# A change to a kernel

A Trainium2 kernel in raw Bass. Each change is traced through the code before it is run; then its result is given, and at the end why.

## The inputs

The reference program's inputs, by name, type and shape:

~~~text
L0_attn_x: float32 [8, 512, 128]
L0_attn_Wq: float32 [128, 128]
L0_attn_bq: float32 [128]
L0_attn_Wk: float32 [128, 128]
L0_attn_bk: float32 [128]
L0_attn_Wv: float32 [128, 128]
L0_attn_bv: float32 [128]
L0_attn_Wo: float32 [128, 128]
L0_attn_bo: float32 [128]
L0_ffn_W1: float32 [8, 128, 512]
L0_ffn_b1: float32 [8, 512]
L0_ffn_W2: float32 [8, 512, 128]
L0_ffn_b2: float32 [8, 128]
L0_ffn_Wr: float32 [128, 8]
L0_ffn_br: float32 [8]
L1_attn_Wq: float32 [128, 128]
L1_attn_Wk: float32 [128, 128]
L1_attn_Wv: float32 [128, 128]
L1_attn_Wo: float32 [128, 128]
L1_ffn_router_w: float32 [16, 128]
L1_ffn_router_b: float32 [16]
L1_ffn_w1: float32 [16, 128, 512]
L1_ffn_b1: float32 [16, 512]
L1_ffn_w2: float32 [16, 512, 128]
L1_ffn_b2: float32 [16, 128]
~~~

## The kernel

This version passes the check below. Parts that the changes do not touch are left out, as marked.

~~~python
from contextlib import ExitStack
import concourse.bass as bass
import numpy as np
from concourse import mybir
ALU = mybir.AluOpType
ACT = mybir.ActivationFunctionType
F32 = mybir.dt.float32
BF16 = mybir.dt.bfloat16
I32 = mybir.dt.int32
U32 = mybir.dt.uint32
AX_X = mybir.AxisListType.X
P = 128
D = 128
BATCHES, SEQ = 8, 512
TOKENS = BATCHES * SEQ
NT = TOKENS // P
GT = SEQ // P
NG = NT // GT
HEADS = 16
HD = D // HEADS
DFF = 512
FC = DFF // P
LN_EPS = 1e-5
CAPACITY = -(-5 * TOKENS * 2 // (4 * 16))
E0, S0 = 8, 2
E1, S1 = 16, CAPACITY // P
MOE = [dict(E=E0, S=S0, tiles=TOKENS * 2 // (S0 * P) + E0 - 1), dict(E=E1, S=S1, tiles=E1)]
assert CAPACITY == S1 * P
SLOTS = max(m["tiles"] * m["S"] * P for m in MOE)
PAIRS = 2 * TOKENS
ROW = D + 1
TAG = 65536.0
NEG = -3.0e38
WROW = FC * P + FC * D + FC + D
FFN0, ATTN, FFN1, LINATTN = range(4)
SUBLAYERS = [FFN0, ATTN, FFN0, FFN1, LINATTN, FFN1]
PARTS = 3
QK_ROWS = PARTS * PARTS * HD
STACK = 96
M_ROW = QK_ROWS
RING = 4
PAIR = 2
def constant_layout():
    at, out = 0, {}
    for name, n in [("ident", P), ("before", P), ("ones", P), ("tokid", NT), ("eoff", NT * E1),
                    ("keep", E1 * NT), ("jtab", E0 * 16), ("tiletab", MOE[0]["tiles"] * E0),
                    ("trash", SLOTS // P), ("blockmask", D), ("headmask", HEADS),
                    ("rope_c", SEQ), ("rope_s", SEQ)]:
        out[name] = (at, n)
        at += n
    return out, at
def constants():
    lay, n = constant_layout()
    c = np.zeros((P, n), np.float32)
    def put(name, v):
        a, w = lay[name]
        c[:, a:a + w] = np.broadcast_to(v, (P, w))
    p = np.arange(P)
    put("ident", np.eye(P))
    put("before", p[:, None] < p[None, :])
    put("ones", 1.0)
    put("tokid", np.arange(NT)[None, :] * P + p[:, None])
    put("eoff", np.tile(np.arange(E1) - 64.0, NT)[None, :])
    put("keep", np.tile(np.arange(NT) != 0, E1)[None, :])
    put("jtab", np.tile(np.arange(16) * S0 * P, E0)[None, :])
    put("tiletab", np.repeat(np.arange(MOE[0]["tiles"]), E0)[None, :])
    put("trash", PAIRS + np.arange(SLOTS // P)[None, :] * P + p[:, None])
    put("blockmask", (p[:, None] // HD) == (p[None, :] // HD))
# ... lines 69 to 75 stand in the diff
    return c
WEIGHTS = [("wq", D), ("wqr", D), ("wk", D), ("wkr", D), ("wv", D), ("wo", D),
           ("lq", D), ("lkv", 2 * D), ("lo", D), ("r0", E0), ("r1", E1),
           ("bq", 1), ("bqr", 1), ("bk", 1), ("bkr", 1), ("bv", D), ("bo", D),
           ("rb0", GT * E0), ("rb1", GT * E1)]
def weight_layout():
    at, out = 0, {}
    for name, n in WEIGHTS:
        out[name] = (at, n)
        at += n
    return out, at
def build(nc, x_in, cst_in, w_in, ex0_in, ex1_in, out):
    CL, CN = constant_layout()
    WL, WN = weight_layout()
    ex_in = [ex0_in, ex1_in]
    ctx = ExitStack()
    with ctx:
        def sb(name, shape, dt=F32):
            return ctx.enter_context(nc.sbuf_tensor(name, shape, dt))
        def sem(name):
            return ctx.enter_context(nc.semaphore(name))
        X = sb("X", [P, NT, D])
        CST = sb("CST", [P, CN])
        WT = sb("WT", [P, WN])
        BST = sb("BST", [P, NT, 6])
        LN = sb("LN", [P, 12, NT])
        MEAN, RSTD = LN[:, 0, :], LN[:, 1, :]
        XS = sb("XS", [P, 2, GT, D])
        XT = sb("XT", [P, 2, SEQ])
        PS = ctx.enter_context(nc.psum_tensor("PS", [P, 8 * 512], F32))
        def bank(n, a=0, b=512):
            return PS[:, 512 * n + a:512 * n + b]
        def cst(name):
            a, n = CL[name]
            return CST[:, a:a + n]
        def wt(name):
            a, n = WL[name]
            return WT[:, a:a + n]
        ident = cst("ident")
        ARENA = 162 * 256
        arena = sb("arena", [P, ARENA])
        class Carver:
            def __init__(self):
                self.at = 0
            def __call__(self, shape, dt=F32, rows=P):
                n = int(np.prod(shape)) * (2 if dt == BF16 else 4)
                assert n % 4 == 0
                n //= 4
                assert self.at + n <= ARENA, (self.at, n)
                v = arena[0:rows, self.at:self.at + n]
                self.at += n
                if dt != F32:
                    v = v.bitcast(dt)
                names = "abcde"[:len(shape)]
                if len(shape) > 1:
                    v = v.rearrange(f"p ({' '.join(names)}) -> p {' '.join(names)}",
                                    **{k: s for k, s in zip(names[:-1], shape[:-1])})
                return v
        cv = Carver()
        XR = cv([2, NT, ROW])
        LG = cv([NT, E1])
        RT = [cv([NT, E1]) for _ in range(6)]
        MB = cv([NT, E1], BF16)
        R1 = cv([20, NT])
        SLOT = cv([2, NT], U32)
        GATE = cv([2, NT])
        RE = cv([8, E0])
        ETF = cv([MOE[0]["tiles"]])
        ET = cv([MOE[0]["tiles"]], I32)
        TT = cv([MOE[0]["tiles"], E0])
        JT = cv([E0, 16])
        WE = cv([RING, WROW])
        XP = cv([RING, S1, ROW])
        XPT = cv([PAIR, S1 * P])
        HT = cv([PAIR, FC, S1 * P])
        YS = cv([RING, S1, D])
        IDF = cv([RING, 3, S1])
        ID = cv([RING, S1], U32)
        YC = cv([2, 2, GT, D])
# ... lines 155 to 160 stand in the diff
        VB = cv([2, GT, HEADS, HD + 1])
        MX = cv([2, HEADS, GT])
        NMB = cv([4 * GT], BF16)
        NMF = cv([2, 4 * GT])
        NMT = cv([P], BF16)
        OT = cv([SEQ])
# ... lines 167 to 173 stand in the diff
        QP = cv([2, PARTS, 2, SEQ], BF16)
        assert cv.at <= at_main
        cv = Carver()
        LQM = cv([2, SEQ])
        LQE = cv([2, SEQ])
        LQF = cv([2, SEQ])
        LKM = cv([2, GT, D])
        LKE = cv([2, GT, D])
        LKF = cv([2, GT, D])
        LV = cv([2, GT, D + 1])
        BD = cv([2, D + HEADS])
        LRD = cv([2, GT, HEADS])
        LDN = cv([2, GT, HEADS])
        LAO = cv([2, GT, D])
        LAT = cv([2, SEQ])
        cv = Carver()
        ZERO = cv([4 * ROW * 10])
        ones_bf = sb("ones_bf", [P, P], BF16)
# ... lines 192 to 198 stand in the diff
        s_dve, s_pool_chain = sem("dve_step"), sem("pool_step")
        s_var, s_sd = sem("variance_ready"), sem("deviation_ready")
        s_xs, s_tr, s_xt = sem("xs_ready"), sem("xs_transposed"), sem("xt_ready")
        s_row0, s_row1 = sem("rows0_copied"), sem("rows1_copied")
        s_lg, s_lgc = sem("logits_done"), sem("logits_copied")
        s_gap, s_ex = sem("score_gap_ready"), sem("gap_exp_ready")
        s_mask, s_rank = sem("chosen_ready"), sem("ranks_done")
        s_slot, s_disp = sem("slots_ready"), sem("rows_dispatched")
        s_xp = [sem(f"tile_rows_in{r}") for r in range(RING)]
        s_we = [sem(f"expert_in{r}") for r in range(RING)]
        s_xpt, s_xpc = sem("tile_transposed"), sem("tile_copied")
        s_h, s_g = sem("hidden_done"), sem("gelu_done")
        s_y, s_yc = sem("y_done"), sem("y_copied")
        s_yo = [sem(f"y_scattered{r}") for r in range(RING)]
        s_yin = [sem(f"y_gathered{u}") for u in range(2)]
        s_comb = sem("group_combined")
        s_final, s_out = sem("x_final"), sem("out_stored")
        s_proj, s_rope, s_rot = sem("projected"), sem("rope_read"), sem("qk_roped")
        s_hi, s_r1, s_mid, s_lo = sem("hi_part"), sem("rest1"), sem("mid_part"), sem("lo_part")
        s_qd = [sem(f"qk_parts_stored{u}") for u in range(2)]
        s_va, s_fill = sem("v_copied"), sem("stack_filled")
        s_vb = sem("v_batch_copied")
        s_st = [[sem(f"stack_in{u}{g}") for g in range(4)] for u in range(2)]
        s_nmi = [sem(f"max_rows_in{g}") for g in range(4)]
        s_e, s_exp = sem("scores_done"), sem("exp_done")
        s_m, s_mr = sem("max_scores_done"), sem("max_done")
        s_nmf, s_nmp, s_nmt = sem("negmax_ready"), sem("negmax_transposed"), sem("negmax_copied")
        s_av, s_ot = sem("av_done"), sem("av_copied")
        s_tp, s_td = sem("av_transposed"), sem("av_normalised")
        s_ap, s_at, s_op, s_od = sem("ao_transposed"), sem("at_copied"), sem("wo_done"), sem("residual_done")
        s_lq, s_lqm, s_lqe, s_lqf = sem("lin_q_done"), sem("lin_q_min"), sem("lin_q_exp"), sem("lin_q_ready")
        s_lk, s_lkm, s_lke, s_lkf = sem("lin_kv_done"), sem("lin_k_min"), sem("lin_k_exp"), sem("lin_k_ready")
        s_lv, s_kv, s_bd = sem("lin_v_ready"), sem("kv_done"), sem("kv_masked")
        s_ln, s_lao, s_la, s_lat = sem("lin_num_done"), sem("lin_out_ready"), sem("lin_out_t"), sem("lin_at_copied")
        s_lo2, s_lres = sem("lin_wo_done"), sem("lin_residual_done")
        block = ctx.enter_context(nc.Block())
        def ffn_of(L):
            return sum(k in (FFN0, FFN1) for k in SUBLAYERS[:L])
        FFNS = [k for k in SUBLAYERS if k in (FFN0, FFN1)]
        def moe_of(f):
            return MOE[0 if FFNS[f] == FFN0 else 1]
        TILES0 = [sum(moe_of(j)["tiles"] for j in range(f)) for f in range(len(FFNS) + 1)]
        def rounds(f, r):
            return len(range(r, moe_of(f)["tiles"], RING))
        def rounds0(f, r):
            return sum(rounds(j, r) for j in range(f))
        def scattered0(f, r):
            return sum(rounds(j, r) * moe_of(j)["S"] * 16 for j in range(f))
        class Chain:
            def __init__(self, eng, s):
                self.eng, self.s, self.n, self.base = eng, s, 0, 0
            def __call__(self, ins):
                ins.then_inc(self.s, 1)
                self.n += 1
                self.eng.wait_ge(self.s, self.base + self.n)
            def loop(self, i, k, first=0):
                self.start, self.k = self.n, k
                self.base, self.n = i * k + (self.start - first * k), 0
            def ended(self, count):
                assert self.n == self.k, (self.n, self.k)
                self.base, self.n = 0, self.start + count * self.k
        @block.sync
        def _(sp):
            sp.dma_start(X[:, :, :], x_in.rearrange("(t p) d -> p t d", p=P)).then_inc(s_x, 16)
            sp.dma_start(CST[:, :], cst_in).then_inc(s_cst, 16)
            sp.dma_start(WT[:, :], w_in).then_inc(s_wt, 16)
            sp.wait_ge(s_zero, 1)
            nclear = 0
            for a in range(0, SLOTS, P * 40):
                sp.dma_start(BUF[a:a + P * 40, :].rearrange("(p r) c -> p (r c)", p=P),
                             ZERO[:, :]).then_inc(s_cleared, 16)
                nclear += 1
            for a in range(0, PAIRS, P * 32):
                sp.dma_start(YK[a:a + P * 32, :].rearrange("(p r) c -> p (r c)", p=P),
                             ZERO[:, 0:32 * D]).then_inc(s_cleared, 16)
                nclear += 1
            sp.dma_start(ZD.rearrange("a b -> (a b)").rearrange("(a b) -> a b", a=8),
                         ZERO[0:8, 0:256].bitcast(BF16)).then_inc(s_cleared, 16)
            nclear += 1
            assert nclear * 16 == CLEARED
            def moe(L):
                f = ffn_of(L)
                m, T0 = moe_of(f), TILES0[ffn_of(L)]
                S, tiles, ex = m["S"], m["tiles"], ex_in[SUBLAYERS[L] == FFN1]
                sp.wait_ge(s_disp, 16 * 2 * NT * (f + 1))
                if S == S0:
                    sp.wait_ge(s_slot, 2 * f + 1)
                def load(i, c):
                    tau, r = i * RING + c, c % RING
                    if not (isinstance(i, int) and i == 0 and c < RING):
                        sp.wait_ge(s_yc, T0 + tau - (RING - 1))
                    sp.dma_start(XP[:, r, 0:S, :], BUF[bass.ds(tau * (S * P), S * P), :]
                                 .rearrange("(j p) c -> p j c", p=P)).then_inc(s_xp[r], 16)
                    if S == S0:
                        e = sp.value_load(ET[0:1, bass.ds(tau, 1)], min_val=0, max_val=E0 - 1)
                    else:
                        e = tau
                    sp.dma_start(WE[:, r, :], ex[bass.ds(e, 1)].rearrange("o p n -> p (o n)"))\
                      .then_inc(s_we[r], 16)
                for c in range(RING):
                    load(0, c)
                whole = tiles // RING - 1
                with sp.Fori(0, whole) as i:
                    for c in range(RING):
                        load(i, RING + c)
                for c in range(RING * (whole + 1), tiles):
                    load(0, c)
                for r in range(RING):
                    sp.wait_ge(s_yo[r], scattered0(f + 1, r))
                src = YK[0:PAIRS, :].rearrange("(k t p) c -> p k t c", k=2, p=P)
                def fetch(i, u):
                    if not (isinstance(i, int) and i == 0):
                        sp.wait_ge(s_comb, i * 2 + (f * NG + u - 1))
                    for k in range(2):
                        sp.dma_start(YC[:, u, k], src[:, k, bass.ds(i * (2 * GT) + u * GT, GT), :])\
                          .then_inc(s_yin[u], 16)
                fetch(0, 0)
                fetch(0, 1)
                with sp.Fori(1, NG // 2) as i:
# ... lines 318 to 347 stand in the diff
                        has = (i >= 0 if g == 0 else i + 1 < NG) if lo else True
                        if has and not (lo and g == 0 and i >= NG):
                            bb = i if g == 0 else i + 1
                            pp = par if g == 0 else 1 - par
                            sp.wait_ge(s_nmt, bb * 4 + gg + 1)
                            for k in range(2):
                                sp.dma_start(
                                    QS[M_ROW + k:M_ROW + k + 1, pp, 4 * gg:4 * gg + 4, :]
                                    .rearrange("o h (a t) -> o (h a) t", t=P),
                                    NMT[16 * k:16 * k + 16, :]).then_inc(s_nmi[gg], 16)
                        if (not lo) or (0 <= i and i + 2 < NG):
                            sp.wait_ge(s_e, i * 32 + 8 * g + 8)
                            load(i + 2, par, g)
                iteration(-1, 1, True, True)
                iteration(0, 0, True, True)
                with sp.Fori(0, (LOOP_HI - 3) // 2) as i:
                    iteration(i * 2 + 1, 1, False, False)
                    iteration(i * 2 + 2, 0, False, False)
                for i in range(LOOP_HI - 2, NG + 1):
                    iteration(i, i % 2, True, True)
            for L, kind in enumerate(SUBLAYERS):
                if kind in (FFN0, FFN1):
                    moe(L)
                elif kind == ATTN:
                    attention(L)
            sp.wait_ge(s_final, NG)
            sp.dma_start(out.rearrange("(t p) d -> p t d", p=P), X[:, :, :]).then_inc(s_out, 16)
            sp.wait_ge(s_out, 16)
        @block.gpsimd
        def _(pool):
            nc.gpsimd.memset(ZERO[:, :], 0.0).then_inc(s_zero, 1)
            def moe(L):
                f = ffn_of(L)
                m, T0 = moe_of(f), TILES0[ffn_of(L)]
                S, tiles = m["S"], m["tiles"]
                if f == 0:
                    pool.wait_ge(s_cleared, CLEARED)
                with pool.Fori(0, NG // 2) as i:
                    for u in range(2):
                        pool.wait_ge(s_xs, i * 2 + (NG * L + u + 1))
                        pool.tensor_copy(XR[:, 1, bass.ds(i * 2 * GT + u * GT, GT), 0:D], XS[:, u])\
                            .then_inc(s_row1, 1)
                pool.wait_ge(s_row0, NG * (f + 1))
                pool.wait_ge(s_row1, NG * (f + 1))
                pool.wait_ge(s_slot, 2 * f + 2)
                for t in range(NT):
                    for k in range(2):
                        pool.indirect_dma_start(BUF, bass.IndirectOffsetOnAxis(ap=SLOT[:, k, t:t + 1], axis=0),
                                                XR[:, k, t, :], None).then_inc(s_disp, 16)
                def scatter(i, c):
                    tau, r = i * RING + c, c % RING
                    pool.wait_ge(s_yc, T0 + tau + 1)
                    pool.nop(nofuse=True)
                    for s in range(S):
                        pool.indirect_dma_start(YK, bass.IndirectOffsetOnAxis(ap=ID[:, r, s:s + 1], axis=0),
                                                YS[:, r, s, :], None).then_inc(s_yo[r], 16)
                whole = tiles // RING
                with pool.Fori(0, whole) as i:
                    for c in range(RING):
                        scatter(i, c)
# ... lines 408 to 424 stand in the diff
                    pool.tensor_copy(VB[:, 1 - par], VA[:, bass.ds(i * GT + GT, GT)]).then_inc(s_vb, 1)
                pool.wait_ge(s_va, NG)
                values(-1, 1, False)
                values(0, 0, False)
                with pool.Fori(0, (LOOP_HI - 1) // 2) as i:
                    values(i * 2 + 1, 1, True)
                    values(i * 2 + 2, 0, True)
            for L, kind in enumerate(SUBLAYERS):
                if kind in (FFN0, FFN1):
                    moe(L)
                elif kind == ATTN:
                    attention(L)
        @block.scalar
        def _(act):
            def deviation(L):
                act.wait_ge(s_var, L + 1)
                act.activation(LN[:, 7, :], LN[:, 6, :], ACT.Sqrt).then_inc(s_sd, 1)
            def transposed_group(L, i, u):
                act.wait_ge(s_tr, i * 2 + (NG * L + u + 1))
                act.activation(XT[:, u, :], bank(u), ACT.Copy).then_inc(s_xt, 1)
            def moe(L):
                f = ffn_of(L)
                m, T0 = moe_of(f), TILES0[ffn_of(L)]
                S, tiles = m["S"], m["tiles"]
                func = ACT.Gelu_apprx_tanh if SUBLAYERS[L] == FFN0 else ACT.Gelu
                deviation(L)
                with act.Fori(0, NG // 2) as i:
                    for u in range(2):
                        transposed_group(L, i, u)
                        act.activation(XR[:, 0, bass.ds(i * 2 * GT + u * GT, GT), 0:D], XS[:, u], ACT.Copy)\
                           .then_inc(s_row0, 1)
                act.wait_ge(s_gap, f + 1)
                act.activation(R1[:, 5, :], R1[:, 4, :], ACT.Exp).then_inc(s_ex, 1)
                def gelus(i, c):
                    tau, r = i * RING + c, c % RING
                    for q in range(FC):
                        act.wait_ge(s_h, tau * FC + (T0 * FC + q + 1))
                        if q == 0 and not (isinstance(i, int) and i == 0 and c < PAIR):
                            act.wait_ge(s_y, T0 + tau - (PAIR - 1))
                        act.activation(HT[:, c % PAIR, q, 0:S * P], PS[:, 1024 * (q % 2):1024 * (q % 2) + S * P],
                                       func, bias=WE[:, r, 2 * DFF + q:2 * DFF + q + 1]).then_inc(s_g, 1)
                for c in range(RING):
                    gelus(0, c)
                whole = tiles // RING - 1
                with act.Fori(0, whole) as i:
                    for c in range(RING):
                        gelus(i, RING + c)
                for c in range(RING * (whole + 1), tiles):
                    gelus(0, c)
            def attention(L):
                deviation(L)
                def split(i, u):
# ... lines 477 to 483 stand in the diff
                split(0, 0)
                split(0, 1)
                with act.Fori(1, NG // 2) as i:
                    split(i, 0)
                    split(i, 1)
                def iteration(i, par, peeled):
                    has_m = not peeled or i + 1 < NG
                    has_e = not peeled or 0 <= i < NG
                    for s in range(HEADS):
                        g, j = s // 4, s % 4
                        if has_e:
                            exp(i, par, s, 0)
                        if j == 0 and (not peeled or 0 <= 4 * i + g - 2 < 4 * NG):
                            G = i * 4 + (g - 2)
                            act.wait_ge(s_av, G + 1)
                            if not (peeled and 4 * i + g - 2 == 0):
                                act.wait_ge(s_tp, G)
                            act.activation(OT[:, :], bank(6), ACT.Copy).then_inc(s_ot, 1)
                        if j == 3:
                            b, gg = (i, 3) if g == 0 else (i + 1, g - 1)
                            if not peeled or (0 <= b < NG):
                                act.wait_ge(s_nmp, b * 4 + gg + 1)
                                if not (peeled and b == 0 and gg == 0):
                                    bb, g2 = (b, gg - 1) if gg else (b - 1, 3)
                                    act.wait_ge(s_nmi[g2], bb * 32 + 32)
                                act.activation(NMT[0:32, :], bank(7, 0, P)[0:32, :], ACT.Copy).then_inc(s_nmt, 1)
                        if s == 8 and (not peeled or 0 <= i - 1 < NG):
                            act.wait_ge(s_ap, i)
                            act.activation(AT[:, :], bank(7), ACT.Copy).then_inc(s_at, 1)
                        if has_e:
                            exp(i, par, s, 1)
                def exp(i, par, s, w):
                    g, j = s // 4, s % 4
                    act.wait_ge(s_e, i * 32 + (2 * s + w + 1))
                    if w == 0 and j == 0 and not (isinstance(i, int) and 4 * i + g < 2):
                        act.wait_ge(s_av, i * 4 + g - 1)
                    act.activation(PT[:, g % 2, j, 2 * w:2 * w + 2, :],
                                   PS[:, 1024 * w:1024 * w + 1024].rearrange("p (a b) -> p a b", a=2),
                                   ACT.Exp, scale=float(1.0 / np.sqrt(HD))).then_inc(s_exp, 1)
                iteration(-1, 1, True)
                iteration(0, 0, True)
                with act.Fori(0, (LOOP_HI - 1) // 2) as i:
                    iteration(i * 2 + 1, 1, False)
                    iteration(i * 2 + 2, 0, False)
                for i in range(LOOP_HI, NG + 1):
                    iteration(i, i % 2, True)
            def linear(L):
                deviation(L)
                def front(i, u):
                    transposed_group(L, i, u)
                    n = i * 2 + (u + 1)
                    act.wait_ge(s_lqm, n)
                    act.activation(LQE[:, u], LQM[:, u], ACT.Exp).then_inc(s_lqe, 1)
                    act.wait_ge(s_lk, n)
                    if not (isinstance(i, int) and i == 0):
                        act.wait_ge(s_kv, n - 2)
                    act.activation(LV[:, u, :, 0:D],
                                   PS[:, 1024:2048].rearrange("p (a b) -> p a b", a=GT)[:, :, D:2 * D],
                                   ACT.Copy).then_inc(s_lv, 1)
                    act.wait_ge(s_lkm, n)
                    act.activation(LKE[:, u], LKM[:, u], ACT.Exp).then_inc(s_lke, 1)
                def back(i, u):
                    n = i * 2 + (u + 1)
                    act.wait_ge(s_la, n)
# ... lines 548 to 551 left out
                with act.Fori(0, NG // 2 - 1) as i:
# ... lines 553 to 565 left out
        def _(pe):
# ... lines 567 to 573 left out
            def moe(L):
                f = ffn_of(L)
                m, T0 = moe_of(f), TILES0[ffn_of(L)]
# ... lines 577 to 596 left out
                with pe.Fori(1, NG // 2 - 1) as i:
# ... lines 598 to 604 left out
                def turn(i, c):
# ... lines 606 to 634 left out
                turn(0, 0)
                turn(0, 1)
                hidden(0, 0)
                whole = (tiles - 2) // RING
                def steps(i):
                    for c in range(1, RING + 1):
                        turn(i, c + 1)
# ... lines 642 to 644 left out
                with pe.Fori(1, whole) as i:
                    steps(i)
                for c in range(RING * whole + 1, tiles + 1):
                    if c + 1 < tiles:
                        turn(0, c + 1)
# ... lines 650 to 652 left out
            def attention(L):
                def front(i, u):
                    pe.wait_ge(s_xt, i * 2 + (NG * L + u + 1))
                    first = isinstance(i, int) and i == 0 and u == 0
                    for n, w in enumerate(("wq", "wqr", "wk", "wkr")):
# ... lines 658 to 669 left out
                with pe.Fori(0, NG // 2 - 1) as i:
# ... lines 671 to 676 left out
                def iteration(i, par, peeled):
                    has_m = not peeled or i + 1 < NG
                    has_e = not peeled or 0 <= i < NG
                    for s in range(HEADS):
# ... lines 681 to 683 left out
                        if has_e:
                            scores(i, par, s, 0)
                        if has_m:
                            if j == 0:
                                pe.wait_ge(s_st[1 - par][g], half(i, 1, par) * LOADS)
                            maxima(i, par, s, 0)
                            maxima(i, par, s, 1)
                        if has_e:
                            scores(i, par, s, 1)
                        if has_m:
                            maxima(i, par, s, 2)
                            maxima(i, par, s, 3)
                        if not peeled or 0 <= 4 * i + g - 1 < 4 * NG:
                            weigh(i, par, g, j, peeled)
                        misc(i, par, s, peeled)
                def half(i, ahead, par):
                    if isinstance(i, int):
                        return (i + ahead) // 2 + 1
                    return HALF[0] + (1 if (par == 1 and ahead == 1) else 0)
                def scores(i, par, s, w):
                    if not (isinstance(i, int) and i == 0 and s == 0):
                        pe.wait_ge(s_exp, i * 32 + (2 * s + w - 1))
                    for k in range(2 * w, 2 * w + 2):
                        mm = pe.matmul(bank(k), KS[0:STACK, par, s, P * k:P * k + P], QS[0:STACK, par, s, :],
                                       start=True, stop=True)
                    mm.then_inc(s_e, 1)
                def maxima(i, par, s, a):
                    if not (isinstance(i, int) and i == -1 and s == 0 and a < 2):
                        pe.wait_ge(s_mr, i * 64 + (64 + 4 * s + a - 1))
                    pe.matmul(bank(4 + a % 2), QS[0:STACK, 1 - par, s, P * a:P * a + P], KS[0:STACK, 1 - par, s, :],
                              start=True, stop=True).then_inc(s_m, 1)
                def weigh(i, par, g, k, peeled):
                    gg = (g - 1) % 4
                    vpar = par if g else 1 - par
# ... lines 718 to 723 left out
                    for j in range(4):
                        h = 4 * gg + j
                        mm = pe.matmul(bank(6)[32 * j:32 * j + HD + 1, :], VB[:, vpar, k, h, :],
# ... lines 727 to 729 left out
                def misc(i, par, s, peeled):
# ... lines 731 to 776 left out
                with pe.Fori(0, (LOOP_HI - 1) // 2) as i:
# ... lines 778 to 783 left out
            def linear(L):
# ... lines 785 to 808 left out
                def b2(i, u):
                    n = i * 2 + (u + 1)
                    pe.wait_ge(s_bd, n)
                    for j in range(GT):
                        mm = pe.matmul(PS[:, 2560 + 256 * j:2560 + 256 * j + D + HEADS],
# ... lines 814 to 843 left out
                with pe.Fori(0, NG // 2 - 1) as i:
# ... lines 845 to 860 left out
        def _(dve):
            chain = Chain(dve, s_dve)
            def group_stats(t0):
                for j in range(GT):
                    ins = dve.bn_stats(BST[:, bass.ds(t0 + j, 1), :].rearrange("p a b -> p (a b)"),
                                       X[:, bass.ds(t0 + j, 1), :].rearrange("p a b -> p (a b)"))
# ... lines 867 to 887 left out
            def normalise(L, i, u, *waits):
                for s, n in waits:
                    dve.wait_ge(s, n)
                for j in range(GT):
                    t = i * (2 * GT) + (GT * u + j)
                    ins = dve.tensor_scalar(XS[:, u, j, :], X[:, bass.ds(t, 1), :].rearrange("p a b -> p (a b)"),
                                            MEAN[:, bass.ds(t, 1)], RSTD[:, bass.ds(t, 1)],
                                            ALU.subtract, ALU.mult)
                ins.then_inc(s_xs, 1)
            def moe(L):
                f = ffn_of(L)
                m, T0 = moe_of(f), TILES0[ffn_of(L)]
# ... lines 900 to 906 left out
                def scores_in(i, u):
                    dve.wait_ge(s_lg, i * 2 + (NG * f + u + 1))
                    dve.tensor_tensor(LG[:, bass.ds(i * (2 * GT) + GT * u, GT), 0:E],
# ... lines 910 to 920 left out
                with dve.Fori(0, NG // 2 - 1) as i:
# ... lines 922 to 1012 left out
                def tile_out(i, c, steps):
# ... lines 1014 to 1017 left out
                    trash = cst("trash")[:, bass.ds(tau * S, S)]
# ... lines 1019 to 1035 left out
                with dve.Fori(1, whole) as i:
# ... lines 1037 to 1046 left out
                with dve.Fori(0, NG // 2) as i:
                    chain.loop(i, 2 if last else 4)
                    for u in range(2):
                        dve.wait_ge(s_yin[u], i * 32 + 32 * (NG // 2 * f + 1))
                        t0 = i * (2 * GT) + GT * u
                        for k in range(2):
                            for j in range(GT):
                                xt = X[:, bass.ds(t0 + j, 1), :].rearrange("p a b -> p (a b)")
                                ins = dve.scalar_tensor_tensor(
                                    out=xt, in0=YC[:, u, k, j, :], scalar=GATE[:, k, bass.ds(t0 + j, 1)],
                                    in1=xt, op0=ALU.mult, op1=ALU.add)
                            if last and k == 1:
                                ins.then_inc(s_comb, 1)
                            else:
                                chain(ins)
                        if not last:
                            group_stats(t0).then_inc(s_comb, 1)
                    chain.ended(NG // 2)
                dve.wait_ge(s_comb, NG * (f + 1))
            def stats_loop():
                with dve.Fori(0, NG) as i:
# ... lines 1068 to 1070 left out
            def attention(L):
                dve.memset(VA[:, :, :, HD:HD + 1], 1.0).then_inc(s_dve, 1)
# ... lines 1073 to 1079 left out
                def rope(i, u):
                    n = i * 10 + 5 * u
                    if not (isinstance(i, int) and i == 0):
                        dve.wait_ge(s_lo, i * 2 + (u - 1))
                    for k, (b0, b1) in enumerate((("bq", "bqr"), ("bk", "bkr"))):
# ... lines 1085 to 1093 left out
                    dve.tensor_tensor(VA[:, bass.ds(i * (2 * GT) + GT * u, GT), :, 0:HD],
                                      bank(6).rearrange("p (t h d) -> p t h d", t=GT, h=HEADS),
                                      wt("bv").rearrange("p (h d) -> p h d", h=HEADS).unsqueeze(1)
                                      .to_broadcast((P, GT, HEADS, HD)), ALU.add).then_inc(s_va, 1)
# ... lines 1098 to 1106 left out
                with dve.Fori(1, NG // 2 - 1) as i:
# ... lines 1108 to 1111 left out
                def iteration(i, par, peeled, steps):
                    has_m = not peeled or i + 1 < NG
                    for s in range(HEADS):
                        g, j = s // 4, s % 4
                        if j == 2 and (not peeled or 0 <= 4 * i + g - 2 < 4 * NG):
# ... lines 1117 to 1120 left out
                            steps(dve.reciprocal(RD[:, :, :], sums[:, :, :, HD]))
                            if gg == 0 and not (peeled and 4 * i + g - 2 < 4):
                                dve.wait_ge(s_ap, i)
                            dve.tensor_tensor(AO.rearrange("p a (h d) -> p a h d", h=HEADS)[:, :, 4 * gg:4 * gg + 4, :],
                                              sums[:, :, :, 0:HD],
                                              RD.unsqueeze(3).to_broadcast((P, GT, 4, HD)), ALU.mult)\
                               .then_inc(s_td, 1)
                        if s == 12 and (not peeled or 0 <= i - 1 < NG):
                            dve.wait_ge(s_op, i)
                            xb = X[:, bass.ds(i * GT - GT, GT), :]
# ... lines 1131 to 1149 left out
                with dve.Fori(0, (LOOP_HI - 1) // 2) as i:
# ... lines 1151 to 1157 left out
            def linear(L):
# ... lines 1159 to 1179 left out
                    dve.tensor_scalar(LKM[:, u], KVb[:, :, 0:D], 0.0, None, ALU.min).then_inc(s_lkm, 1)
                    dve.wait_ge(s_lke, n)
                    dve.scalar_tensor_tensor(out=LKF[:, u], in0=KVb[:, :, 0:D], scalar=0.0, in1=LKE[:, u],
                                             op0=ALU.max, op1=ALU.add).then_inc(s_lkf, 1)
                def b1(i, u):
                    n = i * 2 + (u + 1)
                    dve.wait_ge(s_kv, n)
                    dve.tensor_tensor(BD[:, u, 0:D], bank(4, 0, D), cst("blockmask"), ALU.mult)
                    dve.tensor_scalar(BD[:, u, D:D + HEADS], cst("headmask"), bank(4, D, D + 1), None, ALU.mult)\
                       .then_inc(s_bd, 1)
                def b2(i, u, steps):
                    n = i * 2 + (u + 1)
                    num = PS[:, 2560:2560 + 256 * GT].rearrange("p (a b) -> p a b", a=GT)
                    dve.wait_ge(s_ln, n)
                    steps(dve.tensor_scalar(LDN[:, u], num[:, :, D:D + HEADS], 1e-6, None, ALU.add))
                    steps(dve.reciprocal(LRD[:, u], LDN[:, u]))
                    dve.tensor_tensor(LAO[:, u].rearrange("p a (h d) -> p a h d", h=HEADS),
                                      num[:, :, 0:D].rearrange("p a (h d) -> p a h d", h=HEADS),
                                      LRD[:, u].unsqueeze(3).to_broadcast((P, GT, HEADS, HD)), ALU.mult)\
                       .then_inc(s_lao, 1)
                def b4(i, u, steps):
                    n = i * 2 + (u + 1)
                    dve.wait_ge(s_lo2, n)
                    t0 = i * (2 * GT) + GT * u
                    xb = X[:, bass.ds(t0, GT), :]
                    dve.tensor_tensor(xb, bank(7).rearrange("p (a b) -> p a b", a=GT), xb, ALU.add)\
                       .then_inc(s_lres, 1)
                    dve.wait_ge(s_lres, n)
                    steps(group_stats(t0))
                def both(i, u, i2, u2, steps):
                    f1(i, u)
                    b1(i2, u2)
                    f2(i, u)
                    b2(i2, u2, steps)
                    f3(i, u)
                    b4(i2, u2, steps)
                f1(0, 0)
                f2(0, 0)
                f3(0, 0)
                both(0, 1, 0, 0, chain)
                with dve.Fori(0, NG // 2 - 1) as i:
                    chain.loop(i, 6)
                    both(i + 1, 0, i, 1, chain)
                    both(i + 1, 1, i + 1, 0, chain)
                    chain.ended(NG // 2 - 1)
                i = NG // 2 - 1
                b1(i, 1)
                b2(i, 1, chain)
                b4(i, 1, chain)
            dve.wait_ge(s_x, 16)
            dve.wait_ge(s_cst, 16)
            dve.wait_ge(s_wt, 16)
            dve.wait_ge(s_cleared, CLEARED)
            dve.tensor_copy(before_bf[:, :], cst("before"))
            chain(dve.tensor_copy(ones_bf[:, :], cst("ones")))
            stats_loop()
            for L, kind in enumerate(SUBLAYERS):
                finish_stats(L)
                if kind in (FFN0, FFN1):
                    moe(L)
                elif kind == ATTN:
                    attention(L)
                    stats_loop()
                else:
                    linear(L)
# ... lines 1245 to 1251 stand in the diff
    from concourse.bass_utils import run_bass_kernel_spmd as _run
    a = {k: np.asarray(v) for k, v in inputs.items()}
    turned = (np.arange(D) // HD) * HD + (np.arange(D) + HD // 2) % HD
    def column(v):
# ... lines 1256 to 1269 stand in the diff
    weights = np.ascontiguousarray(np.concatenate([parts[n] for n, _ in WEIGHTS], 1))
    def experts(w1, b1, w2, b2):
        e = w1.shape[0]
        return np.ascontiguousarray(np.concatenate([
            w1,
            w2.reshape(e, FC, P, D).transpose(0, 2, 1, 3).reshape(e, P, FC * D),
            b1.reshape(e, FC, P).transpose(0, 2, 1),
            np.broadcast_to(b2[:, None, :], (e, P, D))], 2))
    arrays = {
        "x": np.ascontiguousarray(a["L0_attn_x"].reshape(TOKENS, D)),
        "constants": constants(),
        "weights": weights,
        "experts0": experts(a["L0_ffn_W1"], a["L0_ffn_b1"], a["L0_ffn_W2"], a["L0_ffn_b2"]),
        "experts1": experts(a["L1_ffn_w1"], a["L1_ffn_b1"], a["L1_ffn_w2"], a["L1_ffn_b2"]),
    }
    nc = _bacc.Bacc("TRN2", target_bir_lowering=False, num_devices=1)
    args = [nc.dram_tensor(n, v.shape, _mybir.dt.from_np(v.dtype), kind="ExternalInput").ap()
            for n, v in arrays.items()]
    out = nc.dram_tensor("out", (TOKENS, D), F32, kind="ExternalOutput").ap()
    build(nc, *args, out)
    r = _run(nc, [arrays], core_ids=[0])
    return r.results[0]["out"].reshape(BATCHES, SEQ, D)
~~~

## The check

Each version is built for the chip and then run in the instruction-level simulator with its race detector on. The run must end, and the outputs must be finite and agree with the reference within bounds. A version can fail by a data race, a semaphore race, a deadlock, NaN or inf, wrong values, a read of memory that it has not written, or a refusal by the build. The simulator fills memory that was never written with NaN and refuses most reads of bytes that still belong to an earlier tile.

## Change 1, to the kernel above

~~~diff
--- before.py
+++ after.py
@@ -69,7 +69,7 @@
     put("headmask", (p[:, None] // HD) == np.arange(HEADS)[None, :])
     inv = (1.0 / 10000.0 ** (np.arange(0, HD, 2) / HD)).astype(np.float32)
     ang = (np.arange(SEQ, dtype=np.float32)[:, None] * inv[None, :]).astype(np.float32).astype(np.float64)
-    dim = p % HD
+    dim = p // HEADS
     ang = ang[:, dim % (HD // 2)].T
     put("rope_c", np.cos(ang))
     put("rope_s", np.sin(ang) * np.where(dim < HD // 2, -1.0, 1.0)[:, None])
@@ -155,6 +155,7 @@
         cv = Carver()
         QS = cv([2, HEADS, SEQ], BF16)
         KS = cv([2, HEADS, SEQ], BF16)
+        at_weights = cv.at
         PT = cv([2, 4, GT, SEQ])
         at_main = cv.at
         VA = cv([NT, HEADS, HD + 1])
@@ -167,7 +168,7 @@
         RD = cv([GT, 4])
         AO = cv([GT, D])
         AT = cv([SEQ])
-        cv.at = 0
+        cv.at = at_weights
         QF = cv([2, 2, SEQ])
         QT = cv([2, SEQ])
         QR = cv([2, 2, SEQ])
@@ -192,7 +193,7 @@
         before_bf = sb("before_bf", [P, P], BF16)
         BUF = nc.dram_tensor("dispatched", (SLOTS + PAIRS, ROW), F32).ap()
         YK = nc.dram_tensor("expert_out", (PAIRS + SLOTS, D), F32).ap()
-        QKD = nc.dram_tensor("qk_parts", (BATCHES, 2, PARTS, P, SEQ), BF16).ap()
+        QKD = nc.dram_tensor("qk_parts", (BATCHES, 2, 2 * PARTS - 1, P, SEQ), BF16).ap()
         ZD = nc.dram_tensor("zero_rows", (2, 4 * SEQ), BF16).ap()
         s_x, s_cst, s_wt = sem("x_loaded"), sem("cst_loaded"), sem("weights_loaded")
         s_zero, s_cleared = sem("zeros_made"), sem("scratch_cleared")
@@ -318,30 +319,36 @@
                     fetch(i, 0)
                     fetch(i, 1)
             def attention(L):
-                with sp.Fori(0, NG // 2) as i:
-                    for u in range(2):
-                        sp.wait_ge(s_lo, i * 2 + u + 1)
-                        for w in range(2):
-                            sp.dma_start(QKD[bass.ds(i * 2 + u, 1), w].rearrange("o a r t -> r (o a) t"),
-                                         QP[:, u, :, w, :]).then_inc(s_qd[u], 16)
-                sp.wait_ge(s_qd[0], 32 * NG // 2)
-                sp.wait_ge(s_qd[1], 32 * NG // 2)
+                def store(b, u):
+                    sp.wait_ge(s_lo, b + 1)
+                    for w, a, n in ((0, 0, PARTS), (1, 0, PARTS), (1, PARTS, PARTS - 1)):
+                        sp.dma_start(QKD[bass.ds(b, 1), w, a:a + n].rearrange("o a r t -> r (o a) t"),
+                                     QP[:, u, 0:n, w, :]).then_inc(s_qd[u], 16)
                 def load(b, par, g):
                     hs = slice(4 * g, 4 * g + 4)
-                    for a in range(PARTS):
-                        src = QKD[bass.ds(b, 1)].rearrange("o w a (h d) t -> (o w) a d h t", d=HD)
-                        for c in range(PARTS):
-                            r = 24 * a + 8 * c
-                            sp.dma_start(QS[r:r + 8, par, hs, :], src[0, a, :, hs, :])\
-                              .then_inc(s_st[par][g], 16)
-                            sp.dma_start(KS[r:r + 8, par, hs, :], src[1, c, :, hs, :])\
-                              .then_inc(s_st[par][g], 16)
+                    n = PARTS * HD
+                    q, k = [QKD[bass.ds(b, 1), w].rearrange("o a (d h) t -> (o a d) (h t)", h=HEADS)
+                            [:, 4 * g * SEQ:4 * (g + 1) * SEQ] for w in range(2)]
+                    for turn in range(PARTS):
+                        sp.dma_start(QS[turn * n:turn * n + n, par, hs, :].rearrange("r h t -> r (h t)"),
+                                     q[0:n]).then_inc(s_st[par][g], 16)
+                        sp.dma_start(KS[turn * n:turn * n + n, par, hs, :].rearrange("r h t -> r (h t)"),
+                                     k[turn * HD:turn * HD + n]).then_inc(s_st[par][g], 16)
                     sp.dma_start(QS[M_ROW:M_ROW + 2, par, hs, :],
                                  ZD.rearrange("a (h t) -> a h t", h=4)).then_inc(s_st[par][g], 16)
+                store(0, 0)
+                store(1, 1)
                 sp.wait_ge(s_fill, 2)
                 for b in range(2):
+                    sp.wait_ge(s_qd[b], STORES)
                     for g in range(4):
                         load(b, b, g)
+                    store(2 + b, b)
+                with sp.Fori(2, NG // 2) as i:
+                    store(i * 2, 0)
+                    store(i * 2 + 1, 1)
+                sp.wait_ge(s_qd[0], STORES * NG // 2)
+                sp.wait_ge(s_qd[1], STORES * NG // 2)
                 def iteration(i, par, lo, hi):
                     for g in range(4):
                         gg = g - 1 if g else 3
@@ -408,17 +415,15 @@
                 for c in range(RING * whole, tiles):
                     scatter(0, c)
             def attention(L):
+                pool.wait_ge(s_comb, NG * ffn_of(L))
+                pool.memset(QS[64:STACK], 0.0).then_inc(s_fill, 1)
+                pool.memset(KS[64:STACK], 1.0).then_inc(s_fill, 1)
                 with pool.Fori(0, NG // 2) as i:
                     for u in range(2):
                         pool.wait_ge(s_hi, i * 2 + u + 1)
                         pool.tensor_tensor(QR[:, u], QF[:, u], QP[:, u, 0], ALU.subtract).then_inc(s_r1, 1)
                         pool.wait_ge(s_mid, i * 2 + u + 1)
                         pool.tensor_tensor(QP[:, u, 2], QR[:, u], QP[:, u, 1], ALU.subtract).then_inc(s_lo, 1)
-                pool.wait_ge(s_qd[0], 32 * NG // 2)
-                pool.wait_ge(s_qd[1], 32 * NG // 2)
-                pool.memset(QS[64:STACK], 0.0).then_inc(s_fill, 1)
-                pool.memset(KS[64:STACK], 1.0).then_inc(s_fill, 1)
-                pool.wait_ge(s_fill, 2)
                 def values(i, par, wait):
                     if wait:
                         pool.wait_ge(s_av, i * 4)
@@ -477,7 +482,7 @@
                     transposed_group(L, i, u)
                     act.wait_ge(s_rot, i * 2 + (u + 1))
                     if not (isinstance(i, int) and i == 0):
-                        act.wait_ge(s_qd[u], i * 32)
+                        act.wait_ge(s_qd[u], i * STORES)
                     act.activation(QP[:, u, 0], QF[:, u], ACT.Copy).then_inc(s_hi, 1)
                     act.wait_ge(s_r1, i * 2 + (u + 1))
                     act.activation(QP[:, u, 1], QR[:, u], ACT.Copy).then_inc(s_mid, 1)
@@ -1245,7 +1250,8 @@
             dve.tensor_copy(RE[:, 7, 0:1], cst("ones")[:, 0:1]).then_inc(s_final, NG)
 CLEARED = 16 * (SLOTS // (P * 40) + PAIRS // (P * 32) + 1)
 LOOP_HI = NG - 1
-LOADS = 16 * (2 * PARTS * PARTS + 1)
+STORES = 16 * 3
+LOADS = 16 * (2 * PARTS + 1)
 def kernel(**inputs):
     import concourse.bacc as _bacc
     from concourse import mybir as _mybir
@@ -1256,14 +1262,16 @@
         return v.reshape(P, 1)
     def every(v, n=1):
         return np.broadcast_to(np.tile(v.reshape(1, -1), (1, n)), (P, v.size * n))
+    by_dim = np.arange(D).reshape(HEADS, HD).T.reshape(-1)
+    rotated = turned[by_dim]
     parts = {
-        "wq": a["L0_attn_Wq"].T, "wqr": a["L0_attn_Wq"][turned].T,
-        "wk": a["L0_attn_Wk"].T, "wkr": a["L0_attn_Wk"][turned].T,
+        "wq": a["L0_attn_Wq"][by_dim].T, "wqr": a["L0_attn_Wq"][rotated].T,
+        "wk": a["L0_attn_Wk"][by_dim].T, "wkr": a["L0_attn_Wk"][rotated].T,
         "wv": a["L0_attn_Wv"].T, "wo": a["L0_attn_Wo"].T,
         "lq": a["L1_attn_Wq"].T, "lkv": np.concatenate([a["L1_attn_Wk"].T, a["L1_attn_Wv"].T], 1),
         "lo": a["L1_attn_Wo"].T, "r0": a["L0_ffn_Wr"], "r1": a["L1_ffn_router_w"].T,
-        "bq": column(a["L0_attn_bq"]), "bqr": column(a["L0_attn_bq"][turned]),
-        "bk": column(a["L0_attn_bk"]), "bkr": column(a["L0_attn_bk"][turned]),
+        "bq": column(a["L0_attn_bq"][by_dim]), "bqr": column(a["L0_attn_bq"][rotated]),
+        "bk": column(a["L0_attn_bk"][by_dim]), "bkr": column(a["L0_attn_bk"][rotated]),
         "bv": every(a["L0_attn_bv"]), "bo": every(a["L0_attn_bo"]),
         "rb0": every(a["L0_ffn_br"], GT), "rb1": every(a["L1_ffn_router_b"], GT),
     }
~~~

### Trace

1. The hunks, in order.
- `constants`: `dim = p // HEADS` for `rope_c`, `rope_s`.
- Attention carver: `at_weights` is marked after `KS`; `QF`, `QT`, `QR`, `QP` start there instead of at 0.
- `QKD`: part axis 3 → 5.
- Sync `attention`: new `store` (3 DMAs, `s_qd[u]`), new `load` (7 DMAs, `s_st[par][g]`), stores and first loads interleaved.
- Pool `attention`: `QS`/`KS` memsets move to the front behind `s_comb`; the waits on `s_qd` and `s_fill` go.
- Scalar `split`: `s_qd[u]` threshold `i * STORES`.
- `STORES = 48`, `LOADS = 112`.
- Host: q/k weights and biases permuted by `by_dim`.

2. Permutation. `by_dim[d*16 + h] = h*8 + d`, so partition p holds head p % 16, dimension p // 16. `dim = p // HEADS` gives 0..7, matching. `rotated[p] = turned[h*8+d] = h*8 + (d+4)%8`, the partner in the same head. The sign `dim < HD // 2` follows d. Biases use the same index arrays. Consistent.

3. Arena, in 4-byte words per partition. `QS`: 2·16·512·2/4 = 8192; `KS` 8192; `at_weights` = 16384. `PT`: 2·4·4·512 = 16384, so `at_main` = 32768. Front buffers: `QF` 2048, `QT` 1024, `QR` 2048, `QP` 3072 = 8192, ending at 24576 ≤ 32768. The assert holds. They no longer alias `QS`/`KS`; they alias `PT`.

4. Can `exp` write `PT` while a store still reads `QP` (words 21504–24576)? `exp(0,0,0,0)` writes `PT[:,0,0,0:2]`, words 16384–17408 (`QF`). It follows all splits in the scalar queue and waits `s_e ≥ 1`; scores follow all PE fronts. Does anything tie it to the last stores and the last pool read of `QF`? Sync waits `s_qd[0]`, `s_qd[1]` ≥ 48·8//2 = 192 before `iteration(-1, ...)`, which issues the `NMT` → `QS[M_ROW]` DMAs counted on `s_nmi`. Store 7 waits `s_lo ≥ 8`, after pool's last use of `QF`, `QR`. Scalar in iteration -1, g=2, j=3 (b=0, gg=1) executes `act.wait_ge(s_nmi[g2], bb * 32 + 32)` with g2=0, bb=0, before any `exp` of iteration 0. That chain (stores complete → `s_nmi[0]` = 32 → scalar → `exp`) is printed. Closed.

5. Memsets. `QS[64:STACK]`, `KS[64:STACK]` cover words 0–16384 on partitions 64–95, start quadrant 2, SBUF, legal for GpSimd. In the MoE carve these words hold `XR` (0–8256), `LG` 512, `RT` 3072, `MB` 256, `R1` 640, `SLOT`, `GATE` (12800–12864), small tables, then `WE` from about 13400 (row 1156, ring 4). For L=1, `ffn_of(1)` = 1 and the wait is `s_comb ≥ 8`. `s_comb` is raised by `group_stats(t0)` after `chain(ins)` on the combine, the last `GATE` reader. Each combine follows `s_yin`, whose fetch follows sync's waits on every `s_yo[r]`; those scatters follow `s_yc`, hence the expert work on `WE`, and all tile loads follow `s_disp`, the dispatches reading `XR` and `SLOT`. All earlier users are behind value 8, and 8 is reached in the first MoE. The two memsets touch different buffers. Ordered.

6. Removed `pool.wait_ge(s_fill, 2)`: what followed on pool was `values`, touching `VB`, `VA` (above 32768). Now the followers are `QR`/`QP` subtractions above 16384. No overlap with the memsets. Sync keeps `sp.wait_ge(s_fill, 2)` ahead of the first load that writes rows 64–73. The removed `s_qd` waits guarded the old alias only.

7. Stores. `store(b,u)`: w=0 parts 0:3; w=1 parts 0:3; w=1 slots 3:5 from `QP[:, u, 0:2, 1]`. So K holds parts 0,1,2,0,1. Shapes [128,3,512] and [128,2,512] match on both sides, bf16 to bf16, no cast. Q slots 3, 4 stay unwritten.

8. Loads. A `QKD[b,w]` row r = d·16 + h; `(o a d) (h t)` merges a (stride 128·512), d (stride 16·512) and h,t contiguously into [40, 8192]. Column slice 2048 = 4 heads. `q[0:24]` reads parts 0–2 only, so unwritten Q slots are never read. `k[turn*8 : turn*8+24]`: turn 0 rows 0–23 (0,1,2), turn 1 rows 8–31 (1,2,0), turn 2 rows 16–39 (2,0,1); maximum row 39 is in bounds. Pairs with q parts (0,1,2): (0,0)(1,1)(2,2); (0,1)(1,2)(2,0); (0,2)(1,0)(2,1): all nine, same d in each row. Destination rows 0–71, partition in dim 0, `(h t)` contiguous for four adjacent heads. Rows 72–73 from `ZD`, disjoint. DMA count 2·3+1 = 7, 112 = `LOADS`.

9. `s_qd` counts. Sync order: store 0 (waits `s_lo ≥ 1`), store 1 (`s_lo ≥ 2`), `s_fill`, then b=0: wait `s_qd[0] ≥ 48`, four loads, `store(2, 0)`; b=1 likewise, `store(3, 1)`; loop i=2,3 stores 4–7. Could different increments meet 48? The Trainium skill's "DMA: Bandwidth & Descriptors" page warns that two DMAs in flight on one semaphore can fill a partial count. Here only three DMAs on `s_qd[0]` exist before the wait, and 48 is their full sum; `store(2,0)` is issued after sync's own wait. Scalar waits `s_qd[u] ≥ i·48`: for i=1, 48; the next increments come from store 2+u, which waits `s_lo ≥ 3+u`, reached only after scalar's split(1,u), past that wait. i=2 → 96, store 4+u needs split(2,u); i=3 → 144, store 6+u needs split(3,u). Final 192 is the total of four stores. Every wait is exact and precedes the next increment.

10. `QP` reuse. Scalar overwrites `QP[:,u,0]`, `QP[:,u,1]` after the `s_qd` wait; pool overwrites `QP[:,u,2]` after `s_mid`, later still. The third DMA of a store is inside the 48. Closed.

11. Deadlock? store 2 needs `s_lo ≥ 3` ← split(1,0) ← `s_qd[0] ≥ 48` ← store 0, issued earlier. store 3 ← split(1,1) ← store 1. store 4 ← `s_qd[0] ≥ 96` ← store 2. `s_fill` depends only on `s_comb ≥ 8`, which needs nothing from attention. Pool's memsets precede its `s_hi` wait without needing it. No cycle.

12. Later loads. `load(i + 2, par, g)` reads batches 2–7 after both 192 waits, and overwrites the stack after `s_e ≥ i·32 + 8g + 8`, unchanged. Early loads of batches 0, 1 write `QS`/`KS` while fronts run on words above 16384 and on `XS`, `XT`, `VA`: disjoint. Rows 0–63 of the old MoE contents are ordered through `s_fill` ← `s_comb`. PE waits `s_st ≥ half·LOADS`, one batch of 112 per use. Rows 74–95 hold memset values 0 and 1, as before. `sp.Fori(2, 4)` passes `i*2` to `bass.ds` and `wait_ge`, register expressions as elsewhere. The PE `s_nmi` waits and the DVE rope body lie in lines left out.

13. Weighing. No fault follows from the printed lines. The riskiest new access is the `exp` write to `PT` over `QF`/`QR`/`QP`, closed by `sp.wait_ge(s_qd[1], STORES * NG // 2)` ahead of the `NMT` DMAs and `act.wait_ge(s_nmi[g2], bb * 32 + 32)`; next is the early memset, closed by `pool.wait_ge(s_comb, NG * ffn_of(L))`. The part pairing, layout and counts agree. The forecast is a pass.

Verdict before the run: it passes the check (chance of passing: 80 in 100).

### Result

The version failed with a data race.

~~~text
RaceCondition: Serialization hazard (Pool instruction with Q7 core 0 writing SBUF partitions 64-79 then Pool instruction with Q7 core 4 writing SBUF partitions 64-79): the earlier instruction is Pool instruction #157 and engine Pool is only synchronized with Pool instructions through #13 when the current instruction issues; two Q7 cores both reading, or both writing, the same 16 SBUF partitions at the same time can corrupt data and hang the Pool engine (seen on trn2 hardware). Make the Pool engine wait for the earlier instruction's completion before it issues the current one.
Earlier instruction:
I-1734 :  PL Memset out=[dt.bfloat16@arena_set+5324800:[[82944, 32], [1, 16384]]] mode=Const constant=16256  update:S[stack_filled]++1
Current instruction:
I-1745 :  PL TensorTensor wait:S[hi_part]>=R[Pool_tmp_1742] out=[dt.float32@arena_set+19456:[[41472, 128], [1, 1024]]] in=[dt.float32@arena_set+16384:[[41472, 128], [1, 1024]], dt.bfloat16@arena_set+43008:[[82944, 128], [1, 1024]]] op=AluOpType.subtract  update:S[rest1]++1
~~~

## Trying a fix

The earlier instruction, #157 (I-1734), is the Pool memset of `KS[64:STACK]`: bf16, constant 16256 (1.0), 32 partitions, raising `s_fill`. The current one, I-1745, is the first subtraction into `QR[:, u]`, over 128 partitions, waiting only on `s_hi`. Cores are counted from the operand's start partition, so partitions 64-79 belong to core 0 in the memset and to core 4 in the subtraction. Disjoint words do not help: two cores may write those partitions together. The change moved both memsets ahead of the subtractions and dropped `pool.wait_ge(s_fill, 2)`. A repair can make Pool wait for both memsets before its first subtraction. Restoring that wait directly after them covers both and keeps the early fill. Earlier Pool copies to `XR` are already awaited through `s_row1`.

~~~diff
--- before.py
+++ after.py
@@ -419,4 +419,5 @@
                 pool.memset(QS[64:STACK], 0.0).then_inc(s_fill, 1)
                 pool.memset(KS[64:STACK], 1.0).then_inc(s_fill, 1)
+                pool.wait_ge(s_fill, 2)
                 with pool.Fori(0, NG // 2) as i:
                     for u in range(2):
~~~

Two memsets raise `s_fill` to exactly 2, so the restored wait completes both before any subtraction. They need only `s_comb` at 8, which the first MoE supplies, so no cycle arises. Subtractions and `values` copies all start at partition 0 and keep one core mapping. The remaining risk is a second fault hidden behind this early stop, in the new stores, loads or the `PT` overlap, whose counts and orders agreed on recounting. Chance of passing: 88 in 100.

The patched version passed the check.

The check found no second fault behind the first; the patched version was not run on a chip. The patch cures the fault: Pool now has both memsets complete before the first subtraction. It keeps the early fill and gives up only letting Pool issue subtractions while the memsets still run. The wait could equally stand inside the loop, right after `pool.wait_ge(s_hi, i * 2 + u + 1)`.

## Why change 1 failed

The Trainium skill's "GPSIMD Engine Reference" says consecutive Pool instructions are no barrier between Q7 cores; by the message, two cores writing the same 16 partitions need a completion wait, and it reports corruption and hangs on trn2. Before the change, the two `s_qd` waits put the memsets after every subtraction, and the `s_fill` wait put them before `values`.

The trace in hindsight. Step 6 went wrong. It found the removed `pool.wait_ge(s_fill, 2)` and closed it with "Now the followers are `QR`/`QP` subtractions above 16384. No overlap with the memsets." The addresses are right, but the step assumed that Pool instructions on disjoint bytes need no order. Its sentence "The removed `s_qd` waits guarded the old alias only." is too narrow for the same reason: those waits also held the old memsets behind the subtractions on the same partitions. That does no harm here, because the memsets now come first.

The printed code showed the signs. In the original kernel the wait already stood before `values`, whose `VB` and `VA` lie from word 32768 up, so byte overlap with `values` could not have been its purpose. At `i` = 0, `u` = 0, ahead of the first subtraction, `pool.wait_ge(s_hi, i * 2 + u + 1)` has no path from `s_fill`. A path through sync begins at `i` = 2, through stores 2 and 3, which sync issues after its own wait on `s_fill`.

Step 5 checked only what precedes the memsets and the two memsets against each other, not what follows them. Step 13's "No fault follows from the printed lines" is false, and so is its claim that the early memset is closed by `pool.wait_ge(s_comb, NG * ffn_of(L))`, which orders only what comes before it. The counts in steps 3, 4, 8 and 9 recount correctly, and the trace named no fault at all.

To carry over. When a change moves a GpSimd compute instruction, or drops a wait between two of them, compare their start partitions. Where they put different Q7 cores on the same 16 partitions and both read or both write there, the later one must be ordered after the earlier one's completion, even when the bytes are disjoint and whichever of the two starts higher. Two instructions with one core mapping, such as the two memsets here, need no such wait. A removed wait that guarded no shared bytes in the old code needs its purpose found before it is closed.
